# A change to a kernel

A Trainium2 kernel in raw Bass. Each change is traced through the code before it is run; then its result is given, and at the end why.

## The inputs

The reference program's inputs, by name, type and shape:

~~~text
x: float32 [16, 64, 256]
ctx_2048: float32 [16, 64, 256]
g_xattn: float32 [1]
g_ffn: float32 [1]
L0_xattn_ln_w: float32 [256]
L0_xattn_ln_b: float32 [256]
L0_xattn_wq: float32 [2048, 256]
L0_xattn_wq_scale: float32 []
L0_xattn_q_in_scale: float32 [256]
L0_xattn_wqx: float32 [2048, 256]
L0_xattn_wqx_scale: float32 []
L0_xattn_qx_in_scale: float32 [256]
L0_xattn_wk: float32 [1024, 256]
L0_xattn_wk_scale: float32 []
L0_xattn_k_in_scale: float32 [256]
L0_xattn_wv: float32 [1024, 256]
L0_xattn_wv_scale: float32 []
L0_xattn_v_in_scale: float32 [256]
L0_xattn_w_kv_x: float32 [2048, 256]
L0_xattn_qln_w: float32 [128]
L0_xattn_qln_b: float32 [128]
L0_xattn_kln_w: float32 [128]
L0_xattn_kln_b: float32 [128]
L0_xattn_qxln_w: float32 [128]
L0_xattn_qxln_b: float32 [128]
L0_xattn_kxln_w: float32 [128]
L0_xattn_kxln_b: float32 [128]
L0_xattn_wproj: float32 [256, 4096]
L0_xattn_proj_w_scale: float32 []
L0_xattn_proj_in_scale: float32 []
L0_xattn_proj_smooth: float32 [4096]
L0_ffn_router_w: float32 [16, 256]
L0_ffn_router_bias: float32 [16]
L0_ffn_Wu: float32 [16, 256, 128]
L0_ffn_Wg: float32 [16, 256, 128]
L0_ffn_Wd: float32 [16, 128, 256]
L0_ffn_Su: float32 [1, 256, 256]
L0_ffn_Sg: float32 [1, 256, 256]
L0_ffn_Sd: float32 [1, 256, 256]
~~~

## The kernel

This version passes the check below. Parts that the changes do not touch are left out, as marked.

~~~python
from contextlib import ExitStack
import numpy as np
import concourse.bass as bass
from concourse import mybir
F32 = mybir.dt.float32
F16 = mybir.dt.float16
BF16 = mybir.dt.bfloat16
U16 = mybir.dt.uint16
U32 = mybir.dt.uint32
ALU = mybir.AluOpType
ACT = mybir.ActivationFunctionType
AX = mybir.AxisListType
P = 128
NB, S, H = 16, 64, 256
TOK = NB * S
NT = TOK // P
HC = H // P
D = 128
NH, G = 16, 8
NE, TOPK, FE = 16, 2, 128
NSH = 2
NX = NE + NSH
EPS = 1e-5
FP8_MAX = 448.0
SCORE_SCALE = 1.0 / float(np.sqrt(D))
WKV_SCALE = 64.0
NROWV = 2 * NE + 8 + 2
CAP = TOK
SLOTS = NE * CAP
NBLK = 32
ROW = H + 1
WE = 3 * H
GROUPS = [(0, 7), (7, 8)]
ROWG = [(0, 6), (6, 7), (7, 8)]
FIRST = 6
NUNIT = NT + NBLK // 2
COL = {}
# ... lines 38 to 44 left out
NCOL = _n
BANKS = [("k", 0), ("q", 0), ("q", 1), ("v", 0),
# ... lines 47 to 49 left out
XORDER = ("k", "q", "v", "qx")
FOLDS = [(kind, b, c) for group in (BANKS[0:4], BANKS[4:8], BANKS[8:12], BANKS[12:16])
         for kind, b in group for c in range(2)]
NFOLD = len(FOLDS) // 4
BY_POOL = [5, 7, 9, 11]
ON_PE = [0]
for _kind, _b, _c in FOLDS:
    ON_PE.append(ON_PE[-1] + (_kind != "vx"))
def ge(eng, sem, value):
    if isinstance(value, int) and value <= 0:
        return
    eng.wait_ge(sem, value)
def live(n, back):
    return not isinstance(n, int) or 0 <= n - back < 4 * NT
def shared_tile(u):
    return u if u < FIRST else u - NBLK // 2 if u >= FIRST + NBLK // 2 else None
def run_steps(eng, step, between={}):
    for c in range(4):
        step(0, c)
    between.get(4, lambda: None)()
    with eng.Fori(1, NT - 1) as t:
        for c in range(4):
            step(t, c)
    for n in range(4 * (NT - 1), 4 * NT):
        between.get(n, lambda: None)()
        step(n // 4, n % 4)
def build(nc, x, cols, rowc, ident, cen, tri, slot, ctxT, wkvN, wqN, wkN, wvN, wqxN, wpT, rwT, wffn, out):
    ctx = ExitStack()
    with ctx:
        def sb(name, shape, dt):
            return ctx.enter_context(nc.sbuf_tensor(name, shape, dt))
        def bank(name):
            return ctx.enter_context(nc.psum_tensor(name, [P, 512], F32))
        def sem(name):
            return ctx.enter_context(nc.semaphore(name))
        NU = 4
        NHT = NT // 2
        XW = 4 * HC * P
# ... lines 88 to 103 left out
        NW = {"k": G * D, "q": NH * D, "v": G * D, "qx": NH * D}
# ... lines 105 to 120 left out
        kT = sb("kT", [P, 2, 4, P], F32)
        vv = sb("vv", [P, NU, 512], F32)
        wkv_stage = sb("wkv_stage", [P, 4096], F32)
        reg1 = sb("reg1", [P, 2048], F32)
# ... lines 125 to 146 left out
        NLH = 12
# ... lines 148 to 168 left out
        def carve(n):
            at[0] += n
            assert at[0] <= 22528
            return room[:, at[0] - n:at[0]]
# ... lines 173 to 214 left out
        zbuf = nc.dram_tensor("zbuf", [SLOTS + P, ROW], F32).ap()
        ybuf = nc.dram_tensor("ybuf", [TOPK * TOK, H], F32).ap()
        def fold_bank(j):
            if j >= NFOLD or j in (4, 5):
                return pv_ps[j % 2]
            return (headT_ps, probT_ps)[j % 2]
        def next_folds(n, i):
            if not isinstance(n, int) or n >= 3:
                return range(0)
            return range(NFOLD * (n + 1) + 2 * i, NFOLD * (n + 1) + 2 * i + 2)
        def low_on(engine, j):
            return len([i for i in range(j + 1) if (i in BY_POOL) == (engine == "pool")])
        fold_full = [reg1[:, 0:512], reg1[:, 512:1024]]
        def late_folds(n):
            return range(4, NFOLD) if isinstance(n, int) and n == 0 else range(0)
        def fold_source(j):
            kind, b, c = FOLDS[j]
            o = slice(512 * b, 512 * b + 512)
            if kind == "vx":
                return vx_st[:, c, o], WKV_SCALE, [w[:, c, G * D + 512 * b:G * D + 512 * b + 512] for w in (wkvh, wkvl)]
            if kind == "kx":
                return fold_bank(j)[:, :], WKV_SCALE, [w[:, c, o] for w in (wkvh, wkvl)]
            return fold_bank(j)[:, :], col("in_" + kind, c), [w[kind][:, c, o] for w in (whi, wlo)]
        def col(name, c=0):
            a = COL[name][0] + c
            return colv[:, a:a + 1]
        ld_x = [sem("ld_x0"), sem("ld_x1")]
        ld_cols = sem("ld_cols")
        ld_small = sem("ld_small")
        ld_ctx = sem("ld_ctx")
        ld_wkv = sem("ld_wkv")
        cen_done = sem("cen_done")
        fold_done = sem("fold_done")
        fold_hi = sem("fold_hi")
        fold_lo = sem("fold_lo")
        fold_cast = sem("fold_cast")
        fold_pool = sem("fold_pool")
        ld_w = {k: sem("ld_w" + k) for k in ("k", "q", "v", "qx")}
        ld_wp = sem("ld_wp")
        ld_route = sem("ld_route")
        fill_ready = sem("fill_ready")
        fill_done = sem("fill_done")
        ld_we = [sem(f"ld_we{i}") for i in range(5)]
        prep_done = sem("prep_done")
        tanh_done = sem("tanh_done")
        ln_in = sem("ln_in")
        ln_mid = sem("ln_mid")
        ln_root = sem("ln_root")
        dchain = sem("dchain")
        xn_done = sem("xn_done")
        xT0_done = sem("xT0_done")
        xT0_evac = sem("xT0_evac")
        xT_done = sem("xT_done")
        xT_evac = sem("xT_evac")
        xin_done = sem("xin_done")
        xclip_done = sem("xclip_done")
        xabs_done = sem("xabs_done")
        xmag_done = sem("xmag_done")
        xbig_done = sem("xbig_done")
        xgrid_done = sem("xgrid_done")
        ctx_hi = sem("ctx_hi")
        ctx_ready = sem("ctx_ready")
        proj_done = sem("proj_done")
        proj_evac = sem("proj_evac")
        bn_done = sem("bn_done")
        achain = sem("achain")
        var_done = sem("var_done")
        log_done = sem("log_done")
        root_done = sem("root_done")
        nchain = sem("nchain")
        coef_done = sem("coef_done")
        norm0_done = sem("norm0_done")
        norm1_done = sem("norm1_done")
        norm2_done = sem("norm2_done")
        headT_done = sem("headT_done")
        headT_evac = sem("headT_evac")
        score_done = sem("score_done")
        max_done = sem("max_done")
        sub_done = sem("sub_done")
        exp_done = sem("exp_done")
        sum_done = sem("sum_done")
        rinv_done = sem("rinv_done")
        probn_done = sem("probn_done")
        prob_out = sem("prob_out")
        v_full = sem("v_full")
        probT_done = sem("probT_done")
        pv_done = sem("pv_done")
        y_done = sem("y_done")
        clip_done = sem("clip_done")
        abs_done = sem("abs_done")
        mag_done = sem("mag_done")
        big_done = sem("big_done")
        catq_done = sem("catq_done")
        op_done = sem("op_done")
        res_done = sem("res_done")
        z_done = sem("z_done")
        z_evac = sem("z_evac")
        logit_done = sem("logit_done")
        rows_done = sem("rows_done")
        rstat_done = sem("rstat_done")
        scale_done = sem("scale_done")
        twin_done = sem("twin_done")
        index_done = sem("index_done")
        rexp_in = sem("rexp_in")
        rexp_done = sem("rexp_done")
        mask_done = sem("mask_done")
        rank_done = sem("rank_done")
        pos_done = sem("pos_done")
        scattered = sem("scattered")
        table_done = sem("table_done")
        zb_ld = [sem(f"zb_ld{i}") for i in range(3)]
        idx_done = sem("idx_done")
        zbT_done = sem("zbT_done")
        zbT_evac = sem("zbT_evac")
        up_done = sem("up_done")
        silu_done = sem("silu_done")
        hid_done = sem("hid_done")
        down_done = sem("down_done")
        we_done = sem("we_done")
        out_done = sem("out_done")
        y_out = [sem(f"y_out{i}") for i in range(3)]
        yg_ld = [sem(f"yg_ld{t}") for t in range(NT)]
        y_ready = sem("y_ready")
        stored = sem("stored")
        up_ps = [proj_ps[0], headT_ps]
        down_ps = [score_ps, pv_ps[0]]
        zbT_ps = [out_ps, pv_ps[1]]
        route_ps = proj_ps[1][:, 0:NT * NE].rearrange("p (t e) -> p t e", e=NE)
        count_ps = proj_ps[1][:, NT * NE:(NT + 1) * NE]
        ZBANKS = [(proj_ps[0], 0, 2), (proj_ps[1], 2, 4), (proj_ps[0], 4, 6), (proj_ps[0], 6, 7), (out_ps, 7, 8)]
        def row_of(t, k):
            first = GROUPS[0][1]
            return zrow[0][:, t, k, :] if t < first else zrow[1][:, t - first, k, :]
        block = ctx.enter_context(nc.Block())
        @block.sync
        def _(sp):
            for half in range(2):
                sp.dma_start(xs[:, half * NHT * H:(half + 1) * NHT * H].rearrange("p (t d) -> p t d", t=NHT),
                             x[half * NHT * P:(half + 1) * NHT * P, :].rearrange("(t p) d -> p t d", p=P))\
                  .then_inc(ld_x[half], 16)
            sp.wait_ge(ld_w["k"], 16)
            sp.dma_start(ctx_st.rearrange("p (c t) -> p c t", c=HC),
                         ctxT.rearrange("(c p) t -> p c t", p=P)).then_inc(ld_ctx, 16)
            sp.wait_ge(ld_w["q"], 16)
            sp.dma_start(wkv_st, wkvN).then_inc(ld_wkv, 16)
            sp.wait_ge(ld_wp, 16)
            sp.wait_ge(fill_ready, 1)
            sp.dma_start(zbuf.rearrange("(r p) w -> p r w", p=P),
                         fill[:, :].unsqueeze(1).to_broadcast([P, SLOTS // P + 1, ROW])).then_inc(fill_done, 16)
            sp.wait_ge(proj_done, 4 * NU * NT)
            for i in range(5):
                part = slice(0, NSH * WE) if i == 0 else slice((4 * i - 2) * WE, (4 * i + 2) * WE)
                sp.dma_start(wall[:, part], wffn[:, part]).then_inc(ld_we[i], 16)
            sp.wait_ge(table_done, 1)
            base = [sp.value_load(bbase[j:j + 1, 0:1], min_val=0, max_val=SLOTS) for j in range(2)]
            sp.wait_ge(fill_done, 16)
            sp.wait_ge(scattered, 16 * NT * TOPK)
            for s in range(NBLK // 2):
                if s >= 3:
                    sp.wait_ge(zbT_done, s - 2)
                    sp.wait_ge(idx_done, s - 2)
                for b in range(2):
                    sp.dma_start(zb[s % 3][:, b, :], zbuf[bass.ds(base[b], P), :]).then_inc(zb_ld[s % 3], 16)
                base = [sp.value_load(bbase[j:j + 1, 0:1], min_val=0, max_val=SLOTS)
                        for j in range(2 * s + 2, min(2 * s + 4, NBLK))]
            for i in range(3):
                sp.wait_ge(y_out[i], 32 * len(range(i, NBLK // 2, 3)))
            yrows = ybuf.rearrange("(k t p) d -> t p k d", k=TOPK, t=NT)
            for t in range(NT):
                sp.dma_start(yg[:, t, :, :], yrows[t]).then_inc(yg_ld[t], 16)
            for t in range(NT):
                sp.wait_ge(y_ready, t + 1)
                sp.dma_start(out[t * P:(t + 1) * P, :], xs[:, t * H:(t + 1) * H]).then_inc(stored, 16)
            sp.wait_ge(stored, 16 * NT)
        @block.gpsimd
        def _(gp):
            for k, w in (("k", wkN), ("q", wqN), ("v", wvN), ("qx", wqxN)):
                gp.dma_start(wraw[k].rearrange("p h i -> p (h i)"), w).then_inc(ld_w[k], 16)
            def load_output_weights():
                gp.wait_ge(ld_wkv, 16)
                gp.dma_start(wp[:, :, :], wpT.rearrange("(h p) o -> p h o", p=P)).then_inc(ld_wp, 16)
            def inputs_over_scale(T):
                gp.wait_ge(xT_evac, 4)
                ge(gp, xgrid_done, T)
                gp.tensor_tensor(xin[:, :].rearrange("p (j c t) -> p j c t", j=4, c=HC),
                                 xT[:, :, bass.ds(T * P, P)].unsqueeze(1).to_broadcast([P, 4, HC, P]),
                                 sinv[:, :].rearrange("p (j c) -> p j c", j=4).unsqueeze(3)
                                 .to_broadcast([P, 4, HC, P]), ALU.mult).then_inc(xin_done, 1)
            for i, j in enumerate(BY_POOL):
                _, _, (high, low) = fold_source(j)
                gp.wait_ge(fold_hi, j + 1)
                gp.tensor_copy(high, fold_full[i % 2]).then_inc(fold_cast, 1)
                gp.wait_ge(fold_cast, i + 1)
                gp.tensor_tensor(low, fold_full[i % 2], high, ALU.subtract).then_inc(fold_pool, 1)
            gp.wait_ge(prep_done, 1)
            def context_halves():
                gp.wait_ge(ld_ctx, 16)
                high = ctxh[:, :, :].rearrange("p c t -> p (c t)")
                gp.tensor_copy(high, ctx_st).then_inc(ctx_hi, 1)
                gp.wait_ge(ctx_hi, 1)
                gp.tensor_tensor(ctxl[:, :, :].rearrange("p c t -> p (c t)"), ctx_st, high, ALU.subtract)\
                  .then_inc(ctx_ready, 1)
            def chained(sem, ins, count):
                ins.then_inc(sem, 1)
                gp.wait_ge(sem, count)
            xin16 = xin[:, :].bitcast(F16)
            def inputs_round(T):
                gp.wait_ge(xmag_done, T + 1)
                gp.tensor_tensor(xin16, xin[:, :], xm[:, :], ALU.add).then_inc(xbig_done, 1)
                gp.wait_ge(xbig_done, T + 1)
                gp.tensor_tensor(xq[:, bass.ds(T * XW, XW)], xin16, xm[:, :], ALU.subtract).then_inc(xgrid_done, 1)
            def variance(n, x):
                gp.wait_ge(bn_done, n + 1)
                ge(gp, coef_done, n)
                gp.tensor_tensor(va[:, :], st[:, :, 2], epsc[:, x, :], ALU.add).then_inc(var_done, 1)
                gp.wait_ge(var_done, n + 1)
                gp.tensor_tensor(vw[:, :], va[:, :], newt[:, 0, :], ALU.mult).then_inc(achain, 1)
            def coefficients(n):
                gp.wait_ge(achain, n + 1)
                gp.wait_ge(root_done, n + 1)
                chained(nchain, gp.tensor_tensor(nw[:, 0, :], vw[:, :], r0[:, :], ALU.mult), 3 * n + 1)
                chained(nchain, gp.tensor_tensor(nw[:, 1, :], nw[:, 0, :], r0[:, :], ALU.mult), 3 * n + 2)
                chained(nchain, gp.tensor_tensor(nw[:, 0, :], nw[:, 1, :], newt[:, 1, :], ALU.add), 3 * n + 3)
                ge(gp, norm0_done, n)
                ge(gp, norm1_done, n)
                ge(gp, norm2_done, n)
                gp.tensor_tensor(cw[:, :], nw[:, 0, :], r0[:, :], ALU.mult).then_inc(coef_done, 1)
            def norm_bank(n, c, i):
                r = raw[c % 2][i].rearrange("p (h d) -> p h d", d=D)
                gp.wait_ge(coef_done, n + 1)
                gp.tensor_tensor(r, r, cw[:, 4 * i:4 * i + 4].unsqueeze(2).to_broadcast([P, 4, D]), ALU.mult)\
                  .then_inc((norm0_done, norm1_done, norm2_done)[i], 1)
            def normalise(w, s):
                gp.wait_ge(rinv_done, w + 1)
                ge(gp, probT_done, w - 1)
                gp.tensor_tensor(probn[s].rearrange("p (g t) -> p g t", t=S),
                                 prob[s].rearrange("p (g t) -> p g t", t=S),
                                 rinv[:, s, :].unsqueeze(2).to_broadcast([P, 8, S]),
                                 ALU.mult).then_inc(probn_done, 1)
            def step(t, c):
                n = NU * t + c
                proj, attend = live(n, 0), live(n, 2)
                if attend:
                    normalise(n - 2, c % 2)
                if proj:
                    variance(n, c // 2)
                    coefficients(n)
                    norm_bank(n, c, 1)
                    norm_bank(n, c, 2)
                if isinstance(n, int) and n == 0:
                    context_halves()
                if c == 0 and live(n, -NU):
                    inputs_over_scale(t + 1)
                if c == 2 and live(n, -NU):
                    inputs_round(t + 1)
                if isinstance(n, int) and n == 0:
                    load_output_weights()
            def twin_rows(g):
                gp.wait_ge(rows_done, GROUPS[g][1])
                gp.tensor_copy(zrow[g][:, :, 1, 0:H], zrow[g][:, :, 0, 0:H]).then_inc(twin_done, 1)
            def scatter(g):
                gp.wait_ge(fill_done, 16)
                gp.wait_ge(index_done, g + 1)
                gp.wait_ge(twin_done, g + 1)
                gp.wait_ge(pos_done, g + 1)
                for t in range(*GROUPS[g]):
                    for k in range(TOPK):
                        gp.indirect_dma_start(zbuf, bass.IndirectOffsetOnAxis(pos[:, t, k:k + 1], 0),
                                              row_of(t, k), None).then_inc(scattered, 16)
            last = NU * NT
            run_steps(gp, step)
            normalise(last - 2, 0)
            twin_rows(0)
            normalise(last - 1, 1)
            scatter(0)
            scatter(1)
            def index_rows(s):
                gp.wait_ge(zb_ld[s % 3], 32 * (s // 3 + 1))
                for b in range(2):
                    ins = gp.tensor_copy(bslot[:, 2 * s + b:2 * s + b + 1], zb[s % 3][:, b, H:ROW].bitcast(U32))
                ins.then_inc(idx_done, 1)
            for s in range(3):
                index_rows(s)
            for s in range(NBLK // 2):
                gp.wait_ge(out_done, FIRST + s + 1)
                gp.wait_ge(idx_done, s + 1)
                for b in range(2):
                    gp.indirect_dma_start(ybuf, bass.IndirectOffsetOnAxis(bslot[:, 2 * s + b:2 * s + b + 1], 0),
                                          yb[s % 3][:, b, :], None, bounds_check=TOPK * TOK - 1,
                                          oob_is_err=False).then_inc(y_out[s % 3], 16)
                if s + 3 < NBLK // 2:
                    index_rows(s + 3)
        @block.scalar
        def _(act):
            act.dma_start(colv[:, :], cols).then_inc(ld_cols, 16)
            act.dma_start(idf[:, :], ident).then_inc(ld_small, 16)
            act.dma_start(cenf[:, :], cen).then_inc(ld_small, 16)
            act.dma_start(rowv[:, :], rowc).then_inc(ld_route, 16)
            act.dma_start(trif[:, :], tri).then_inc(ld_route, 16)
            act.dma_start(slots[:, :], slot).then_inc(ld_route, 16)
            act.dma_start(rws[:, :, :], rwT.rearrange("(c p) e -> p c e", p=P)).then_inc(ld_route, 16)
            act.wait_ge(ld_cols, 16)
            a = COL["g_x"][0]
            act.activation(th[:, :], colv[:, a:a + 2], ACT.Tanh).then_inc(tanh_done, 1)
            act.preload_act_table_set("natural_log_exp_and_others")
            def root(n, src, mid, dst):
                act.wait_ge(ln_in, n + 1)
                act.activation(mid, src, ACT.Ln).then_inc(ln_mid, 1)
                act.wait_ge(ln_mid, n + 1)
                act.activation(dst, mid, ACT.Exp, scale=-0.5).then_inc(ln_root, 1)
            act.wait_ge(ld_small, 32)
            act.activation(cenb[:, :], cenf[:, :], ACT.Copy)
            act.activation(idb0[:, :], idf[:, :], ACT.Copy).then_inc(cen_done, 1)
            act.wait_ge(prep_done, 1)
            root(0, tw[:, 0, :], tw[:, 1, :], tw[:, 2, :])
            def fold_high(j):
                if FOLDS[j][0] == "vx":
                    act.wait_ge(ld_wkv, 16)
                else:
                    act.wait_ge(fold_done, ON_PE[j + 1])
                src, scale, (dst, _) = fold_source(j)
                if j in BY_POOL:
                    i = BY_POOL.index(j)
                    ge(act, fold_pool, i - 1)
                    dst = fold_full[i % 2]
                act.activation(dst, src, ACT.Copy, scale=scale).then_inc(fold_hi, 1)
            for j in range(2):
                fold_high(j)
            act.wait_ge(xT0_done, 1)
            for c in range(HC):
                act.activation(xT[:, c, 0:P], proj_ps[1][:, c * P:(c + 1) * P], ACT.Identity,
                               scale=col("lnw", c), bias=col("lnb", c)).then_inc(xT0_evac, 1)
            def inputs_out(half):
                o = P if half == 0 else 0
                for c in range(HC):
                    act.wait_ge(xT_done, HC * half + c + 1)
                    act.activation(xT[:, c, half * 512 + o:half * 512 + 512], wide_ps[c][:, o:512], ACT.Identity,
                                   scale=col("lnw", c), bias=col("lnb", c)).then_inc(xT_evac, 1)
            inputs_out(0)
            for j in range(2, 4):
                fold_high(j)
            def evacuate(n, c, i):
                act.wait_ge(proj_done, 4 * n + i + 1)
                ge(act, headT_done, 3 * (n - 2) + i + 1)
                act.activation(raw[c % 2][i], proj_ps[i % 2][:, :], ACT.Copy).then_inc(proj_evac, 1)
            def values_out(t, c):
                n = NU * t + c
                act.wait_ge(proj_done, 4 * n + 4)
                ge(act, pv_done, n - 3)
                scale = col("s_v") if c < 2 else 1.0 / WKV_SCALE
                act.activation(vv[:, c, :], proj_ps[1][:, :], ACT.Copy, scale=scale).then_inc(v_full, 1)
            def roots(n):
                act.wait_ge(var_done, n + 1)
                act.activation(vl[:, :], va[:, :], ACT.Ln).then_inc(log_done, 1)
                act.wait_ge(log_done, n + 1)
                act.activation(r0[:, :], vl[:, :], ACT.Exp, scale=-0.5).then_inc(root_done, 1)
            def norm_bank0(n, c):
                act.wait_ge(coef_done, n + 1)
                for h in range(4):
                    r = raw[c % 2][0][:, h * D:(h + 1) * D]
                    ins = act.activation(r, r, ACT.Copy, scale=cw[:, h:h + 1])
                ins.then_inc(norm0_done, 1)
            def heads_out(n, c, i):
                kind, b = BANKS[4 * c + i]
                act.wait_ge(headT_done, 3 * n + i + 1)
                ge(act, score_done, n - 1)
                if isinstance(n, int) and n == 0 and i == 0:
                    act.wait_ge(fold_done, 2 * NFOLD)
                if kind in ("q", "qx"):
                    dst = qT[:, c % 2, 4 * (b % 2):4 * (b % 2) + 4, :]
                else:
                    dst = kT[:, c % 2, :, :]
                ps = (headT_ps, score_ps, headT_ps)[i]
                act.activation(dst, ps[:, :].rearrange("p (h t) -> p h t", h=4), ACT.Identity,
                               scale=col(kind + "w"), bias=col(kind + "b")).then_inc(headT_evac, 1)
            def expo(w, s):
                act.wait_ge(sub_done, w + 1)
                act.activation(prob[s], prob[s], ACT.Exp, scale=SCORE_SCALE).then_inc(exp_done, 1)
            def prob_copy(w, s):
                act.wait_ge(probT_done, w + 1)
                ge(act, pv_done, w - 1)
                act.activation(probT[s], probT_ps[:, :], ACT.Copy).then_inc(prob_out, 1)
            def step(t, c):
                n, before = NU * t + c, (c - 1) % NU
                proj, heads, attend = live(n, 0), live(n, 1), live(n, 2)
                if proj:
                    evacuate(n, c, 0)
                if isinstance(n, int) and n == 0:
                    inputs_out(1)
                for j in late_folds(n):
                    fold_high(j)
                for j in next_folds(n, 0):
                    fold_high(j)
                if live(n, 3):
                    prob_copy(n - 3, (c - 3) % 2)
                if heads:
                    norm_bank0(n - 1, before)
                if proj:
                    evacuate(n, c, 1)
                for j in next_folds(n, 1):
                    fold_high(j)
                if attend:
                    expo(n - 2, c % 2)
                if proj:
                    evacuate(n, c, 2)
                for j in next_folds(n, 2):
                    fold_high(j)
                if heads:
                    heads_out(n - 1, before, 0)
                if proj:
                    values_out(t, c)
                for j in next_folds(n, 3):
                    fold_high(j)
                if heads:
                    heads_out(n - 1, before, 1)
                if heads:
                    heads_out(n - 1, before, 2)
                if proj:
                    roots(n)
            def z_out(i):
                ps, t0, t1 = ZBANKS[i]
                act.wait_ge(z_done, i + 1)
                act.activation(zT[:, :, t0 * P:t1 * P].rearrange("p c (t o) -> p c t o", o=P),
                               ps[:, 0:(t1 - t0) * HC * P].rearrange("p (t c o) -> p c t o", c=HC, o=P),
                               ACT.Copy).then_inc(z_evac, 1)
            def router_exp(g):
                act.wait_ge(rexp_in, g + 1)
                r = slice(*GROUPS[g])
                act.activation(expd[:, r, :], expd[:, r, :], ACT.Exp).then_inc(rexp_done, 1)
            def row_root(g):
                r = slice(*ROWG[g])
                root(1 + g, tw[:, 0, r], tw[:, 1, r], tw[:, 2, r])
            def rows_out(t):
                act.wait_ge(scale_done, 1 if t < ROWG[0][1] else 2)
                act.activation(row_of(t, 0)[:, 0:H], xs[:, t * H:(t + 1) * H], ACT.Identity, scale=tw[:, 2, t:t + 1],
                               bias=tn[:, 1, t:t + 1]).then_inc(rows_done, 1)
            def late_twins():
                act.wait_ge(rows_done, NT)
                act.activation(zrow[1][:, :, 1, 0:H], zrow[1][:, :, 0, 0:H], ACT.Copy).then_inc(twin_done, 1)
            def unit_silu(u):
                act.wait_ge(up_done, u + 1)
                ge(act, hid_done, u - 1)
                act.activation(sil[u % 2].rearrange("p (b f) -> p b f", b=2),
                               up_ps[u % 2][:, :].rearrange("p (b m f) -> p b m f", b=2, m=2)[:, :, 0, :],
                               ACT.Silu).then_inc(silu_done, 1)
            def block_rows(s):
                act.wait_ge(zbT_done, s + 1)
                ge(act, up_done, FIRST + s - 1)
                act.activation(zTb[s % 2].rearrange("p b c t -> p (b c t)"), zbT_ps[s % 2][:, :],
                               ACT.Copy).then_inc(zbT_evac, 1)
            def block_weights(s):
                base = [NSH * WE + act.value_load(bbase[j:j + 1, 1:2], min_val=0, max_val=(NE - 1) * WE)
                        for j in range(2 * s, 2 * s + 2)]
                ge(act, up_done, FIRST + s - 1)
                for b in range(2):
                    ins = act.activation(wup[s % 2][:, b, :], wall[:, bass.ds(base[b], 2 * H)], ACT.Copy)
                ins.then_inc(we_done, 1)
            last = NU * NT
            run_steps(act, step, {last - 3: lambda: row_root(0),
                                  last - 1: lambda: [rows_out(t) for t in range(0, 3)]})
            for t in range(3, 6):
                rows_out(t)
            z_out(0)
            prob_copy(last - 3, 1)
            norm_bank0(last - 1, 3)
            z_out(1)
            row_root(1)
            expo(last - 2, 0)
            rows_out(6)
            z_out(2)
# ... lines 685 to 715 left out
        def _(pe):
# ... lines 717 to 739 left out
            def input_transposes(half):
                pe.wait_ge(xn_done, half + 2)
                if half == 1:
                    pe.wait_ge(xT_evac, HC)
                for c in range(HC):
                    for j in range(1 - half, NHT):
                        t = NHT * half + j
                        mm = pe.transpose(wide_ps[c][:, j * P:(j + 1) * P],
                                          xn[:, t * H + c * P:t * H + c * P + P], idf[:, :])
                    mm.then_inc(xT_done, 1)
            input_transposes(0)
            def project(t, c, i):
                kind, b = BANKS[4 * c + i]
                n = NU * t + c
                if i == 1:
                    ge(pe, v_full, n)
                else:
                    ge(pe, proj_evac, 3 * n + (0, 0, 1, 2)[i])
                ps = proj_ps[i % 2][:, :]
                first = isinstance(t, int) and t == 0
                if first:
                    j = FOLDS.index((kind, b, 1))
# ... lines 762 to 798 left out
            def scores(w, s):
                pe.wait_ge(headT_evac, 3 * w + 3)
                ge(pe, sub_done, w)
                for g in range(4):
                    for b in range(2):
                        mm = pe.matmul(score_ps[:, (2 * g + b) * S:(2 * g + b + 1) * S], qT[:, s, 2 * g + b, :],
                                       kT[:, s, g, b * S:(b + 1) * S], start=True, stop=True)
                mm.then_inc(score_done, 1)
            def prob_transposes(w, s):
                pe.wait_ge(probn_done, w + 1)
                ge(pe, prob_out, w)
                for g in range(4):
                    mm = pe.transpose(probT_ps[:, g * P:(g + 1) * P], probn[s][:, g * P:(g + 1) * P], idf[:, :])
                mm.then_inc(probT_done, 1)
            def values(w, u):
                pe.wait_ge(prob_out, w + 1)
                pe.wait_ge(v_full, w + 1)
                if isinstance(w, int) and w == 0:
                    pe.wait_ge(fold_lo, low_on("dve", 4 * NFOLD - 1))
                ge(pe, y_done, w)
# ... lines 819 to 825 left out
            def output(w, u, tile):
                pe.wait_ge(catq_done, w + 1)
                if u == 0:
                    ge(pe, res_done, tile)
                for h in range(8):
                    mm = pe.matmul(out_ps[:, 0:H], catq[u % 2][:, h * P:(h + 1) * P], wp[:, 8 * u + h, :],
                                   start=(u == 0 and h == 0), stop=(u == NU - 1 and h == 7))
                mm.then_inc(op_done, 1)
            def z_transposes(i):
                ps, t0, t1 = ZBANKS[i]
                pe.wait_ge(rows_done, t1)
                if i == 0:
                    pe.wait_ge(proj_evac, 3 * NU * NT)
                    pe.wait_ge(v_full, NU * NT)
                elif i == 4:
                    pe.wait_ge(res_done, NT)
# ... lines 842 to 848 left out
            def router(t0, t1):
                pe.wait_ge(z_evac, {0: 3, 6: 4, 7: 5}[t0])
                if t0 == 0:
                    pe.wait_ge(ld_route, 64)
                if t0 == 7:
                    pe.wait_ge(pos_done, 1)
                for t in range(t0, t1):
                    for c in range(HC):
                        mm = pe.matmul(route_ps[:, t, :], zT[:, c, t * P:(t + 1) * P],
                                       rws[:, c, :], start=(c == 0), stop=(c == HC - 1))
                if t0 > 0:
                    mm.then_inc(logit_done, 1)
            def ranks(g):
                pe.wait_ge(mask_done, g + 1)
                t0, t1 = GROUPS[g]
                pe.matmul(route_ps[:, t0:t1, :], trih[:, :], chosen[:, t0:t1, :], start=True, stop=False,
                          skip_group_check=True)
                for t in range(t1 - 1):
                    j = max(t + 1, t0)
                    mm = pe.matmul(route_ps[:, j:t1, :], oneh[:, :],
                                   chosen[:, t:t + 1, :].to_broadcast([P, t1 - j, NE]), start=False, stop=False,
                                   skip_group_check=True)
                if t1 == NT:
                    for t in range(NT):
                        mm = pe.matmul(count_ps, oneh[:, :], chosen[:, t, :], start=False, stop=(t == NT - 1),
                                       skip_group_check=True)
                mm.then_inc(rank_done, 1)
            def step(t, c):
                n, before = NU * t + c, (c - 1) % NU
                proj, heads, attend = live(n, 0), live(n, 1), live(n, 2)
                if proj:
                    project(t, c, 0)
                if isinstance(n, int) and n == 0:
                    input_transposes(1)
                for j in late_folds(n):
                    fold(j)
                for j in next_folds(n, 0):
                    fold(j)
                if live(n, 3):
                    prob_transposes(n - 3, (c - 3) % 2)
                if attend:
                    scores(n - 2, c % 2)
                if proj:
                    project(t, c, 1)
                for j in next_folds(n, 1):
                    fold(j)
                if live(n, 3):
                    values(n - 3, (c - 3) % NU)
                if live(n, 4) and proj:
                    output(n - 4, c, t - 1)
                if proj:
                    project(t, c, 2)
                for j in next_folds(n, 2):
                    fold(j)
                if heads:
                    head_transposes(n - 1, before, 0)
                if live(n, 4) and not proj:
                    output(n - 4, c, t - 1)
                if proj:
                    project(t, c, 3)
                for j in next_folds(n, 3):
                    fold(j)
                if heads:
                    head_transposes(n - 1, before, 1)
                if heads:
                    head_transposes(n - 1, before, 2)
                if isinstance(n, int) and n == 0:
                    pe.wait_ge(xT_evac, 2 * HC)
                if isinstance(n, int) and n == NU - 1:
                    pe.wait_ge(ld_wp, 16)
            for j in range(2, 4):
                fold(j)
            def unit_up(u, z, w):
                ge(pe, hid_done, u - 1)
                for b in range(2):
                    for m in range(2):
                        o = (2 * b + m) * P
                        for c in range(HC):
                            mm = pe.matmul(up_ps[u % 2][:, o:o + P], w(b, c, m), z(b, c),
                                           start=(c == 0), stop=(c == HC - 1))
                mm.then_inc(up_done, 1)
            def unit_down(u, base):
                pe.wait_ge(hid_done, u + 1)
                ge(pe, out_done, u - 1)
                if u == 1:
                    pe.wait_ge(y_done, NU * NT)
                for b in range(2):
                    h = hid[u % 2][:, b * P:(b + 1) * P]
# ... lines 937 to 944 left out
            def shared_up(u):
                t = shared_tile(u)
                if u == 0:
                    pe.wait_ge(ld_we[0], 16)
                    pe.wait_ge(z_evac, 4)
                if u == 1:
                    pe.wait_ge(headT_evac, 3 * NU * NT)
                if t == 7:
                    pe.wait_ge(z_evac, 5)
                unit_up(u, lambda b, c: zT[:, c, t * P:(t + 1) * P],
                        lambda b, c, m: wall[:, b * WE + (2 * c + m) * P:b * WE + (2 * c + m + 1) * P])
            def block_transposes(s):
                pe.wait_ge(zb_ld[s % 3], 32 * (s // 3 + 1))
                ge(pe, zbT_evac, s - 1)
                if s == 0:
                    pe.wait_ge(z_evac, 5)
                for b in range(2):
                    for c in range(HC):
                        mm = pe.transpose(zbT_ps[s % 2][:, (2 * b + c) * P:(2 * b + c + 1) * P],
                                          zb[s % 3][:, b, c * P:(c + 1) * P], idf[:, :])
                mm.then_inc(zbT_done, 1)
            def offsets(s):
                return [NSH * WE + pe.value_load(bbase[j:j + 1, 1:2], min_val=0, max_val=(NE - 1) * WE)
                        for j in range(2 * s, 2 * s + 2)]
            def block_up(u):
                s = u - FIRST
                pe.wait_ge(zbT_evac, s + 1)
                pe.wait_ge(we_done, s + 1)
                unit_up(u, lambda b, c: zTb[s % 2][:, b, c, :],
                        lambda b, c, m: wup[s % 2][:, b, (2 * c + m) * P:(2 * c + m + 1) * P])
            last = NU * NT
            run_steps(pe, step)
            z_transposes(0)
# ... lines 978 to 1032 left out
        def _(ve):
            links = [0]
            def link(ins):
                links[0] += 1
                ins.then_inc(dchain, 1)
                ve.wait_ge(dchain, links[0])
            def newton(r, v, a, b):
                link(ve.tensor_tensor(a, v, r, ALU.mult))
                link(ve.tensor_tensor(b, a, r, ALU.mult))
                link(ve.tensor_scalar(a, b, -0.5, 1.5, ALU.mult, ALU.add))
                link(ve.tensor_tensor(r, r, a, ALU.mult))
            def row_stats(t0, t1, loads=None):
                for t in range(t0, t1):
                    if loads and t % NHT == 0:
                        ve.wait_ge(loads[t // NHT], 16)
                    ins = ve.bn_stats(tst[:, t, :], xs[:, t * H:(t + 1) * H])
                link(ins)
                for t in range(t0, t1):
                    ins = ve.bn_aggr(tmv[:, t, :], tst[:, t, :])
                link(ins)
# ... lines 1053 to 1074 left out
            var, mean = tmv[:, :, 1], tmv[:, :, 0]
            ve.tensor_scalar(tw[:, 0, :], var, 1.0 + EPS, EPS * EPS, ALU.mult, ALU.add).then_inc(ln_in, 1)
            ve.wait_ge(ln_root, 1)
            newton(tw[:, 2, :], tw[:, 0, :], tw[:, 4, :], tw[:, 5, :])
            link(ve.scalar_tensor_tensor(tn[:, 1, :], mean, -1.0, tw[:, 2, :], ALU.mult, ALU.mult))
            def rows_normal(t0, t1):
                for t in range(t0, t1):
                    ins = ve.tensor_scalar(xn[:, t * H:(t + 1) * H], xs[:, t * H:(t + 1) * H],
                                           tw[:, 2, t:t + 1], tn[:, 1, t:t + 1], ALU.mult, ALU.add)
                ins.then_inc(xn_done, 1)
            rows_normal(0, 1)
            rows_normal(1, NHT)
            def fold_low(j):
                if j in BY_POOL:
                    return
                ve.wait_ge(fold_hi, j + 1)
                src, scale, (high, low) = fold_source(j)
                ve.scalar_tensor_tensor(low, src, scale, high, ALU.mult, ALU.subtract).then_inc(fold_lo, 1)
            for j in range(2):
                fold_low(j)
            def to_grid(y, q, sems, n, wait_free=None):
# ... lines 1096 to 1102 left out
                ve.wait_ge(mag, n + 1)
                ve.tensor_tensor(ys[:, :], y, ym[:, :], ALU.add).then_inc(big, 1)
                ve.wait_ge(big, n + 1)
                if wait_free:
                    wait_free()
                ve.tensor_tensor(q, ys[:, :], ym[:, :], ALU.subtract).then_inc(grid, 1)
            def inputs_magnitude(T):
                ve.wait_ge(xin_done, T + 1)
                ve.tensor_scalar(xin[:, :], xin[:, :], FP8_MAX, -FP8_MAX, ALU.min, ALU.max).then_inc(xclip_done, 1)
                ve.wait_ge(xclip_done, T + 1)
                ve.tensor_scalar(xm[:, :].bitcast(U16), xin[:, :].bitcast(U16), 0x7FFF, None,
                                 ALU.bitwise_and).then_inc(xabs_done, 1)
                ve.wait_ge(xabs_done, T + 1)
                ve.tensor_scalar(xm[:, :], xm[:, :].bitcast(BF16), 128.0, 3.0, ALU.mult, ALU.max).then_inc(xmag_done, 1)
# ... lines 1117 to 1122 left out
            ve.wait_ge(xmag_done, 1)
            ve.tensor_tensor(ys[:, :], xin[:, :], xm[:, :], ALU.add).then_inc(xbig_done, 1)
            ve.wait_ge(xbig_done, 1)
            ve.tensor_tensor(xq[:, 0:XW], ys[:, :], xm[:, :], ALU.subtract).then_inc(xgrid_done, 1)
# ... lines 1127 to 1129 left out
            def stats(n, c, i):
                ve.wait_ge(proj_evac, 3 * n + i + 1)
                for h in range(0, 4, 2):
                    ins = ve.bn_stats(st[:, 4 * i + h:4 * i + h + 2, :].rearrange("p h s -> p (h s)"),
                                      raw[c % 2][i][:, h * D:(h + 2) * D].rearrange("p (h d) -> p d h", d=D))
                if i == 2:
                    ins.then_inc(bn_done, 1)
            def softmax_in(w, s):
                s3 = score_ps[:, :].rearrange("p (g t) -> p g t", t=S)
                ve.wait_ge(score_done, w + 1)
                ve.tensor_reduce(mx[:, :], s3, AX.X, ALU.max).then_inc(max_done, 1)
                ve.wait_ge(max_done, w + 1)
                ge(ve, probn_done, w - 1)
                ve.tensor_tensor(prob[s].rearrange("p (g t) -> p g t", t=S), s3,
                                 mx[:, :].unsqueeze(2).to_broadcast([P, 8, S]),
                                 ALU.subtract).then_inc(sub_done, 1)
            def softmax_sum(w, s):
                ve.wait_ge(exp_done, w + 1)
                ve.tensor_reduce(sm[:, :], prob[s].rearrange("p (g t) -> p g t", t=S), AX.X,
                                 ALU.add).then_inc(sum_done, 1)
                ve.wait_ge(sum_done, w + 1)
                ve.reciprocal(rinv[:, s, :], sm[:, :]).then_inc(rinv_done, 1)
            def over_smooth(w, u):
                ve.wait_ge(pv_done, w + 1)
                y3 = yv[:, :].rearrange("p (h t) -> p h t", t=P)
                for b in range(2):
                    ins = ve.tensor_tensor(y3[:, :, b * S:(b + 1) * S],
                                           pv_ps[b][:, :].rearrange("p (h t) -> p h t", t=S),
                                           smi[:, 8 * u:8 * u + 8].unsqueeze(2).to_broadcast([P, 8, S]),
                                           ALU.mult)
                ins.then_inc(y_done, 1)
            def quantise(w, u):
                ve.wait_ge(y_done, w + 1)
                to_grid(yv[:, :], catq[u % 2], (clip_done, abs_done, mag_done, big_done, catq_done), w,
                        lambda: ge(ve, op_done, w - 1))
            def residual(t):
                ve.wait_ge(op_done, NU * (t + 1))
                xt = xs[:, bass.ds(t * H, H)]
                ve.scalar_tensor_tensor(xt, out_ps[:, 0:H], gate[:, 2:3], xt, ALU.mult, ALU.add)\
                  .then_inc(res_done, 1)
                ve.wait_ge(res_done, t + 1)
                ve.bn_stats(tst[:, bass.ds(t, 1), :].rearrange("p a b -> p (a b)"), xt).then_inc(rstat_done, 1)
            def step(t, c):
                n, before = NU * t + c, (c - 1) % NU
                proj, heads, attend = live(n, 0), live(n, 1), live(n, 2)
                if proj:
                    stats(n, c, 0)
                for j in late_folds(n):
                    fold_low(j)
                for j in next_folds(n, 0):
                    fold_low(j)
                if attend:
                    softmax_in(n - 2, c % 2)
                if proj:
                    stats(n, c, 1)
                for j in next_folds(n, 1):
                    fold_low(j)
                if attend:
                    softmax_sum(n - 2, c % 2)
                if proj:
                    stats(n, c, 2)
                for j in next_folds(n, 2):
                    fold_low(j)
                for j in next_folds(n, 3):
                    fold_low(j)
                if live(n, 3):
                    over_smooth(n - 3, (c - 3) % NU)
                if live(n, 3):
                    quantise(n - 3, (c - 3) % NU)
                if proj and c == 1 and live(n, -NU):
                    inputs_magnitude(t + 1)
                if c == 3 and live(n, NU):
                    residual(t - 1)
            iota = rowv[:, NE:2 * NE]
            full = rowv[:, 2 * NE:2 * NE + 8]
            block_no, block_row = rowv[:, NROWV - 2:NROWV - 1], rowv[:, NROWV - 1:NROWV]
            def route_constants():
                ve.wait_ge(ld_route, 64)
                ve.tensor_copy(trih[:, :], trif[:, :])
                ve.tensor_scalar(fill[:, H:ROW].bitcast(U32), slots[:, 0:1], float(TOPK * TOK), None,
                                 ALU.add).then_inc(fill_ready, 1)
                link(ve.tensor_tensor(upto[:, :, :], iota.unsqueeze(1).to_broadcast([P, NE, NE]),
                                      iota.unsqueeze(2).to_broadcast([P, NE, NE]), ALU.is_le))
            def rows_in(g):
                t0, t1 = ROWG[g]
                ve.wait_ge(rstat_done, t1)
                for t in range(t0, t1):
                    ins = ve.bn_aggr(tmv[:, t, :], tst[:, t, :])
                link(ins)
                ve.tensor_scalar(tw[:, 0, t0:t1], var[:, t0:t1], EPS, None, ALU.add).then_inc(ln_in, 1)
            def rows_scale(g):
                r = slice(*ROWG[g])
                ve.wait_ge(ln_root, 2 + g)
                newton(tw[:, 2, r], tw[:, 0, r], tw[:, 4, r], tw[:, 5, r])
                ve.scalar_tensor_tensor(tn[:, 1, r], mean[:, r], -1.0, tw[:, 2, r], ALU.mult, ALU.mult)\
                  .then_inc(scale_done, 1)
            def index_words(g):
                t0, t1 = GROUPS[g]
                ve.tensor_copy(zrow[g][:, :, :, H:ROW].bitcast(U32),
                               slots[:, TOPK * t0:TOPK * t1].rearrange("p (t k a) -> p t k a", k=TOPK, a=1))\
                  .then_inc(index_done, 1)
            def late_rows():
                ve.wait_ge(scale_done, 3)
                for t in range(*GROUPS[1]):
                    ve.tensor_scalar(row_of(t, 0)[:, 0:H], xs[:, t * H:(t + 1) * H],
                                     tw[:, 2, t:t + 1], tn[:, 1, t:t + 1], ALU.mult, ALU.add).then_inc(rows_done, 1)
            def over_experts(a, g):
                return a.unsqueeze(2).to_broadcast([P, GROUPS[g][1] - GROUPS[g][0], NE])
            def route_top(g):
# ... lines 1239 to 1242 left out
                link(ve.tensor_tensor(biased[:, r, :], logits[:, r, :],
                                      rowv[:, 0:NE].unsqueeze(1).to_broadcast([P, t1 - t0, NE]), ALU.add))
                for t in range(t0, t1):
                    ins = ve.max(m8[:, t, :], biased[:, t, :])
# ... lines 1247 to 1251 left out
                link(ve.tensor_tensor(onehot[:, r, :, :], iota.unsqueeze(1).unsqueeze(1).to_broadcast(wide),
                                      i8f[:, r, 0:TOPK].unsqueeze(3).to_broadcast(wide), ALU.is_equal))
                ve.tensor_tensor(chosen[:, r, :], onehot[:, r, 0, :], onehot[:, r, 1, :], ALU.add).then_inc(mask_done, 1)
            def route_shift(g):
                r = slice(*GROUPS[g])
                link(ve.tensor_reduce(rmax[:, r], logits[:, r, :], AX.X, ALU.max))
                ve.tensor_tensor(expd[:, r, :], logits[:, r, :], over_experts(rmax[:, r], g), ALU.subtract)\
                  .then_inc(rexp_in, 1)
            def route_weights(g):
                t0, t1 = GROUPS[g]
                r, wide = slice(t0, t1), [P, t1 - t0, TOPK, NE]
                ve.wait_ge(rexp_done, g + 1)
                link(ve.tensor_tensor(picked[:, r, :, :], onehot[:, r, :, :],
                                      expd[:, r, :].unsqueeze(2).to_broadcast(wide), ALU.mult))
                link(ve.tensor_reduce(etop[:, r, :], picked[:, r, :, :], AX.X, ALU.add))
                link(ve.tensor_reduce(rsum[:, r], etop[:, r, :], AX.X, ALU.add))
                link(ve.reciprocal(rsum[:, r], rsum[:, r]))
                link(ve.scalar_tensor_tensor(coef[:, r, :], etop[:, r, :], gate[:, 1:2],
                                             rsum[:, r].unsqueeze(2).to_broadcast([P, t1 - t0, TOPK]),
                                             ALU.mult, ALU.mult))
            def route_pos(g):
                t0, t1 = GROUPS[g]
                r, wide = slice(t0, t1), [P, t1 - t0, TOPK, NE]
                ve.wait_ge(rank_done, g + 1)
                link(ve.tensor_tensor(picked[:, r, :, :], onehot[:, r, :, :],
                                      route_ps[:, r, :].unsqueeze(2).to_broadcast(wide), ALU.mult))
                link(ve.tensor_reduce(rank[:, r, :], picked[:, r, :, :], AX.X, ALU.add))
                if t1 == NT:
                    link(ve.tensor_copy(count[:, :], count_ps))
                ve.scalar_tensor_tensor(pos[:, r, :], i8f[:, r, 0:TOPK], float(CAP),
                                        rank[:, r, :], ALU.mult, ALU.add).then_inc(pos_done, 1)
            def block_table():
                few = square.rearrange("p e f -> p (e f)")[:, 0:8 * NE].rearrange("p (e b) -> p e b", b=8)
                link(ve.tensor_tensor(few, count[:, :].unsqueeze(2).to_broadcast([P, NE, 8]),
                                      full.unsqueeze(1).to_broadcast([P, NE, 8]), ALU.is_gt))
                link(ve.tensor_reduce(nblk[:, :], few, AX.X, ALU.add))
                link(ve.tensor_tensor(square, upto[:, :, :], nblk[:, :].unsqueeze(1).to_broadcast([P, NE, NE]), ALU.mult))
                link(ve.tensor_reduce(lastb[:, :], square, AX.X, ALU.add))
                ve.tensor_scalar(below[:, 0, :], lastb[:, :], block_no, None, ALU.is_le)
                link(ve.scalar_tensor_tensor(below[:, 1, :], lastb[:, :], block_no, nblk[:, :], ALU.is_le, ALU.mult))
                link(ve.tensor_reduce(bnum[:, 0:2], below[:, :, :], AX.X, ALU.add))
                link(ve.tensor_scalar(bnum[:, 2:3], bnum[:, 1:2], -float(P), block_row, ALU.mult, ALU.add))
                link(ve.scalar_tensor_tensor(bnum[:, 3:4], bnum[:, 0:1], float(CAP), bnum[:, 2:3], ALU.mult, ALU.add))
                ve.tensor_scalar(bbase[:, 1:2], bnum[:, 0:1], float(NE - 1), float(WE), ALU.min, ALU.mult)
                ve.tensor_scalar(bbase[:, 0:1], bnum[:, 3:4], float(SLOTS), None, ALU.min).then_inc(table_done, 1)
            def unit_hidden(u):
                m = up_ps[u % 2][:, :].rearrange("p (b m f) -> p b m f", b=2, m=2)
                q, h = [a[u % 2].rearrange("p (b f) -> p b f", b=2) for a in (sil, hid)]
                ve.wait_ge(silu_done, u + 1)
                ge(ve, down_done, u - 1)
                ve.tensor_tensor(h, m[:, :, 1, :], q, ALU.mult).then_inc(hid_done, 1)
            def unit_out(u):
                ve.wait_ge(down_done, u + 1)
                t = shared_tile(u)
                if t is not None:
                    xt = xs[:, t * H:(t + 1) * H]
                    ve.scalar_tensor_tensor(xt, down_ps[u % 2][:, 0:H], gate[:, 1:2], xt, ALU.mult, ALU.add)\
                      .then_inc(out_done, 1)
                    return
                s = u - FIRST
                if s >= 3:
                    ve.wait_ge(y_out[s % 3], 32 * (s // 3))
                ve.tensor_copy(yb[s % 3].rearrange("p b d -> p (b d)"), down_ps[u % 2][:, :]).then_inc(out_done, 1)
            last = NU * NT
            run_steps(ve, step, {
                NU: route_constants,
                last - 4: lambda: rows_in(0),
                last - 2: lambda: [rows_scale(0), index_words(0)]})
# ... lines 1320 to 1366 left out
            for t in range(NT):
                xt = xs[:, t * H:(t + 1) * H]
                ve.wait_ge(yg_ld[t], 16)
                for k in range(TOPK):
                    ins = ve.scalar_tensor_tensor(xt, yg[:, t, k, :], coef[:, t, k:k + 1], xt, ALU.mult, ALU.add)
                    if k == 0:
                        link(ins)
                ins.then_inc(y_ready, 1)
def kernel(**inputs):
# ... lines 1376 to 1380 left out
    def per_row(a):
        return np.ascontiguousarray(a.reshape(-1, P).T)
    def by_head(w):
        return w.reshape(-1, D, H).transpose(1, 0, 2).reshape(D, -1)
    def by_chunk(w):
        return w.reshape(HC, P, -1).transpose(1, 0, 2).reshape(P, -1)
    def everywhere(a):
        return np.broadcast_to(a.reshape(1, 1), (P, 1))
# ... lines 1389 to 1399 left out
    def experts(we, ws):
        a = np.concatenate([ws[0].reshape(H, NSH, FE).transpose(1, 0, 2), we], axis=0)
        return a.reshape(NX, HC, P, FE).transpose(0, 2, 1, 3)
# ... lines 1403 to 1413 left out
    }
    nc = bacc.Bacc("TRN2", target_bir_lowering=False, num_devices=1)
    feed, args = {}, []
    for name, a in arrays.items():
        a = np.ascontiguousarray(a)
        feed["in_" + name] = a
        args.append(nc.dram_tensor("in_" + name, a.shape, mybir.dt.from_np(a.dtype), kind="ExternalInput").ap())
    args.append(nc.dram_tensor("out_y", (TOK, H), F32, kind="ExternalOutput").ap())
# ... lines 1422 to 1425 left out
~~~

## The check

Each version is built for the chip and then run in the instruction-level simulator with its race detector on. The run must end, and the outputs must be finite and agree with the reference within bounds. A version can fail by a data race, a semaphore race, a deadlock, NaN or inf, wrong values, a read of memory that it has not written, or a refusal by the build. The simulator fills memory that was never written with NaN and refuses most reads of bytes that still belong to an earlier tile.

## Change 1, to the kernel above

~~~diff
--- before.py
+++ after.py
@@ -501,7 +501,7 @@
                 for b in range(2):
                     gp.indirect_dma_start(ybuf, bass.IndirectOffsetOnAxis(bslot[:, 2 * s + b:2 * s + b + 1], 0),
                                           yb[s % 3][:, b, :], None, bounds_check=TOPK * TOK - 1,
-                                          oob_is_err=False).then_inc(y_out[s % 3], 16)
+                                          oob_is_err=False, compute_op=ALU.add).then_inc(y_out[s % 3], 16)
                 if s + 3 < NBLK // 2:
                     index_rows(s + 3)
         @block.scalar
~~~

### Trace

1. The diff has one hunk. In the gpsimd tail loop, the indirect DMA from `yb[s % 3][:, b, :]` into `ybuf` gains `compute_op=ALU.add`. The destination `ybuf`, the offsets `bslot[:, 2 * s + b:2 * s + b + 1]`, the bounds check 2047 and the semaphores `y_out[s % 3]` (+16) keep their values. No shape, tag or bank changes.

2. Is the operation legal where it is issued? The Trainium skill's DMA page gives per-element accumulate to DMAs issued from GpSimd, and this one is `gp.indirect_dma_start`. The source `yb` is copied from an F32 PSUM view, and `ybuf` is declared F32. `yb` is declared in omitted lines, so its dtype is not printed. The new operand adds no PSUM access. The printed lines show no refusal.

3. Do the semaphore counts still hold? For s=0, two DMAs put 32 on `y_out[0]`. At s=3, `unit_out` waits `ve.wait_ge(y_out[s % 3], 32 * (s // 3))`, which is 32 on `y_out[0]`, before `yb[0]` is rewritten. A middle trip, s=8, waits 64 on `y_out[2]`, the increments of s=2 and s=5. The last trip, s=15, waits 160 on `y_out[0]`, from s=0, 3, 6, 9, 12. The sync queue finally waits `32 * len(range(i, NBLK // 2, 3))`: 192, 160, 160. One DMA still gives one increment of 16, so these waits stay reachable and keep their meaning.

4. Can two accumulates meet on the same row? An accumulate reads its destination and writes it later, so overlapping rows in flight would matter. The two DMAs of one s have no wait between them, nor do those of s and s+1 on `ybuf`. The rows come from the last word of each `zb` row. Real rows carry `slots[:, TOPK * t0:TOPK * t1]` through `index_words`, one word per (token, k). That agrees with the later view `"(k t p) d -> t p k d"` of 2048 rows. Each expert's region is `CAP` = 1024 slots wide and `block_row` advances by P, so blocks of one expert do not overlap. A duplicate real row is therefore not indicated, and this closes on unique row words.

5. What of the padding rows? `route_constants` writes `slots[:, 0:1]` plus `float(TOPK * TOK)` into the fill word, so an unused slot carries at least 2048. The bound is `TOPK * TOK - 1` = 2047 with `oob_is_err=False`, so such rows are dropped. Unused blocks start at `float(SLOTS)` = 16384, inside the P extra fill rows of `zbuf`. They also carry words of at least 2048. Nothing is accumulated for them.

6. Is the source ordered? `gp.wait_ge(out_done, FIRST + s + 1)` gives 7 at s=0, 14 at s=7 and 22 at s=15, after six shared tiles plus s+1 pairs of blocks. `gp.wait_ge(idx_done, s + 1)` covers `bslot`, with `index_rows` run three ahead. Both sources are written before the DMA reads them.

7. The remaining operand is new: the old contents of `ybuf`. Who writes those bytes first? The declaration is `zbuf = ...` followed by `ybuf = nc.dram_tensor("ybuf", [TOPK * TOK, H], F32).ap()`, an internal tensor that is not an input. The sync queue's fill DMA targets `zbuf.rearrange("(r p) w -> p r w", p=P)` only. The other printed use of `ybuf` is the view `yrows`, which is read after the `y_out` waits. `ybuf` is not passed to any printed helper. The scatter is its only printed writer.

8. Trip s=0, b=0: a row such as token p's slot is named in range, the DMA reads its 256 old values, and none has been written. Under the stated check, those bytes are NaN. NaN plus a finite expert output is NaN, and it is written back. Before the change, the same DMA overwrote the row and never needed the old value. Trips s=7 and s=15 do the same on their own rows, since each real row is touched once and no earlier pass initialises it.

9. Where does the NaN go? After the three `y_out` waits, `sp.dma_start(yg[:, t, :, :], yrows[t])` loads the rows for t=0 to 7. `ve.scalar_tensor_tensor(xt, yg[:, t, k, :], coef[:, t, k:k + 1], xt, ALU.mult, ALU.add)` multiplies and adds them into `xs`. A finite `coef` does not remove NaN. `y_ready` then releases the store to `out`, so the result is non-finite.

10. Weighing: queue counts, source reuse and row uniqueness close in steps 3 to 6. The unwritten destination in steps 7 to 9 is met on every schedule. Its cause is a read of unwritten DRAM, but the fill turns that read into NaN that reaches the output. The stated refusal concerns bytes belonging to an earlier tile, which does not describe `ybuf`. The forecast is NaN, with the unwritten-read class as the nearer alternative.

Verdict before the run: it produces NaN or inf (chance of passing: 5 in 100).

### Result

The version produced NaN or inf.

~~~text
NonfiniteError: ybuf has 65536 nan elements, 100%
~~~

## Trying a fix

Steps 7 to 9 found it: the accumulate reads unwritten `ybuf`. The 65536 NaN elements, 100%, match one `yrows[t]` load: 128 × 2 × 256. A repair must zero `ybuf` before the first accumulate; ahead of the `zbuf` fill, `fill_done` already carries that order to gpsimd.

~~~diff
--- before.py
+++ after.py
@@ -255,4 +255,5 @@
         fill_ready = sem("fill_ready")
         fill_done = sem("fill_done")
+        y_zeroed = sem("y_zeroed")
         ld_we = [sem(f"ld_we{i}") for i in range(5)]
         prep_done = sem("prep_done")
@@ -360,4 +361,7 @@
             sp.wait_ge(ld_wp, 16)
             sp.wait_ge(fill_ready, 1)
+            sp.dma_start(ybuf.rearrange("(r p) d -> p r d", p=P),
+                         fill[:, 0:H].unsqueeze(1).to_broadcast([P, TOPK * TOK // P, H])).then_inc(y_zeroed, 16)
+            sp.wait_ge(y_zeroed, 16)
             sp.dma_start(zbuf.rearrange("(r p) w -> p r w", p=P),
                          fill[:, :].unsqueeze(1).to_broadcast([P, SLOTS // P + 1, ROW])).then_inc(fill_done, 16)
@@ -1206,4 +1210,5 @@
             def route_constants():
                 ve.wait_ge(ld_route, 64)
+                ve.memset(fill[:, 0:H], 0.0)
                 ve.tensor_copy(trih[:, :], trif[:, :])
                 ve.tensor_scalar(fill[:, H:ROW].bitcast(U32), slots[:, 0:1], float(TOPK * TOK), None,
~~~

All 2048 rows hold zero before `fill_done` reaches 16, which `scatter(0)` awaits before any accumulate, so each real row becomes 0 plus its expert output. Existing counts stay; one semaphore is added and no tile. The vector `memset` completes before `fill_ready`. The remaining risks are a left-out use of `fill` and a race report between unordered accumulates, though their rows are distinct. A pass is likely. Chance of passing: 85 in 100.

The patched version passed the check.

The run confirms that a zeroed `ybuf` makes the accumulates sound; the patched version was not run on a chip. The patch cures the fault and keeps `compute_op=ALU.add`. On the sync queue the `zbuf` fill now waits for the zeroing. No run tested the `memset` hunk alone: left-out lines may already have put zeros in `fill[:, 0:H]`. The printed code shows no other accumulating DMA to mend.

## Why change 1 failed

The deciding rule is on the Trainium skill's DMA page: an accumulating DMA reads its destination and writes it later. Before the change the scatter was a plain write, so each in-range row was overwritten and its old contents did not matter.

A chip could give wrong values too: the sum takes in whatever HBM holds at those rows. No printed line of the changed version writes zeros there, and a rerun over kept contents would add to the previous results. Neither was run on a chip.

The trace in hindsight. The forecast was right, and for the real cause; steps 7 and 8 decided it. Step 8 overstates one trip: at s=15 the second block is never used, because 2048 assignments over 16 experts fill at most 31 blocks of 128, and the first is used only if all 31 are needed. By step 5 such unused blocks add nothing. Steps 9 and 10 also carry the NaN on to `out`, but the message names `ybuf`, so the run ended before that was shown.

The result also settles step 2's question whether the build accepts the operand.

Step 4's unique row words rest on the host contents of `slots`, made in left-out lines of `kernel`. Step 2 left the dtype of `yb` open for the same kind of reason. The NaN values alone do not test row uniqueness. The pass of the patched version agrees with it, since a row summed twice would be expected to give wrong values.

To carry over. When a plain DMA write gains an accumulate operation, treat its destination as a new read and look for the write that initialises every row it names. Correct semaphore counts and an ordered source do not supply that value.
